# A change to a kernel

A Trainium2 kernel in raw Bass. Each change is traced through the code before it is run; then its result is given, and at the end why.

## The inputs

From the reference program:

~~~python
kernel_name = 'mk_seq_preln_d1_jaxref_r4_3ba65b'
~~~

The reference program's inputs, by name, type and shape:

~~~text
L0_attn_x: float32 [32, 512, 256]
L0_attn_Wq: float32 [256, 256]
L0_attn_bq: float32 [256]
L0_attn_Wk: float32 [256, 256]
L0_attn_bk: float32 [256]
L0_attn_Wv: float32 [256, 256]
L0_attn_bv: float32 [256]
L0_attn_Wo: float32 [256, 256]
L0_attn_bo: float32 [256]
L0_attn_W1: float32 [256, 1024]
L0_attn_b1: float32 [1024]
L0_attn_W2: float32 [1024, 256]
L0_attn_b2: float32 [256]
L0_attn_ln1_w: float32 [256]
L0_attn_ln1_b: float32 [256]
L0_attn_ln2_w: float32 [256]
L0_attn_ln2_b: float32 [256]
L0_ffn_tile_sigs: float32 [8, 32]
L0_ffn_W: float32 [8, 256, 256]
L0_ffn_b: float32 [8, 256]
~~~

## The kernel

This version passes the check below. Parts that the changes do not touch are left out, as marked.

~~~python
from contextlib import ExitStack
import math
import numpy as np
import concourse.bass as bass
from concourse import mybir
F32 = mybir.dt.float32
F32R = mybir.dt.float32r
I32 = mybir.dt.int32
U32 = mybir.dt.uint32
ALU = mybir.AluOpType
ACT = mybir.ActivationFunctionType
AX_X = mybir.AxisListType.X
P = 128
NB, L, D = 32, 512, 256
NT = L // P
KD = D // P
NH, HD = 16, 16
NPAIR = NH // 2
DFF = 1024
NM = DFF // P
NE, DPOS = 8, 32
WINDOW = 128
EPS = 1e-5
SCALE = 1.0 / math.sqrt(HD)
# ... lines 25 to 36 stand in the diff
NUNIT = -(-(-(-(L + NE * (SLOTS - 1)) // SLOTS)) // RUN)
NCOL = (NUNIT + DEPTH) * RUN
TAIL = NUNIT % DEPTH
assert SLOTS * NB == P
# ... lines 41 to 67 stand in the diff
    parts["slot_of_row"] = np.broadcast_to(r // NB, (P, P))
    parts["first_row"] = (L * (r % NB) - 1)[:, None]
# ... lines 70 to 85 left out
def build(nc, x, Wq, bq, Wk, bk, Wv, bv, Wo, bo, W1, b1, W2, b2, ln1_w, ln1_b, ln2_w, ln2_b,
          sigs, We, be, consts, at, scratch, out):
    ctx = ExitStack()
    with ctx:
        def sb(name, shape, dt=F32):
            return ctx.enter_context(nc.sbuf_tensor(name, shape, dt))
        def sem(name):
            return ctx.enter_context(nc.semaphore(name))
        score_bank = [ctx.enter_context(nc.psum_tensor(f"score_bank{i}", [P, 512], F32)) for i in range(4)]
# ... lines 95 to 105 stand in the diff
        wo_l = sb("wo_l", [P, KD, D], F32R)
# ... lines 107 to 109 left out
        qkv_bias = sb("qkv_bias", [P, 6])
# ... lines 111 to 115 left out
        x_in = sb("x_in", [P, NT, D])
        normed = sb("normed", [P, NT, D])
# ... lines 118 to 129 stand in the diff
        probs = sb("probs", [P, 4, 7 * 2 * P])
        ctxT = sb("ctxT", [P, 4, L])
        cn_h = sb("cn_h", [P, KD, L], F32R)
        cn_l = sb("cn_l", [P, KD, L], F32R)
# ... lines 134 to 141 stand in the diff
        stats2 = sb("stats2", [P, NT, 6])
# ... lines 143 to 158 left out
        staged = probs[:, :, :].rearrange("p a b -> p (a b)")
# ... lines 160 to 165 left out
        cst = stage2[:, 0:ncst]
# ... lines 167 to 178 stand in the diff
            s = sem(name)
            PER[id(s)] = n
            return s
        x_loaded = counted("x_loaded", 16)
        x_used = counted("x_used", 1)
# ... lines 184 to 186 left out
        nT_ready = counted("nT_ready", KD)
# ... lines 188 to 209 stand in the diff
        ctx_ready = counted("ctx_ready", 4)
# ... lines 211 to 222 left out
        n2Th_done = counted("n2Th_done", KD)
        n2Tl_done = counted("n2Tl_done", KD)
        up_ready = counted("up_ready", NM)
        gelu_done = counted("gelu_done", NM)
        down_ready = counted("down_ready", 2)
# ... lines 228 to 238 stand in the diff
        aggr2_step = counted("aggr2_step", 1)
        sign_done = sem("sign_done")
        def until(eng, s, b, k):
            eng.wait_ge(s, b * PER[id(s)] + k)
        passed = {"DVE": sem("passed_by_dve"), "Pool": sem("passed_by_pool")}
        def apart(eng, name):
            eng.sem_inc(passed[name], 1)
# ... lines 246 to 280 left out
        BIAS_LO = 32
        all_ones = sb("all_ones", [P, P], F32R)
        unit_cols = RUN * D
        spare = ctxT[:, :, :].rearrange("p a b -> p (a b)")
        rows_in = [v.rearrange("p (j d) -> p j d", j=RUN) for v in
                   [stage2[:, unit_cols * i:unit_cols * (i + 1)] for i in range(4)] +
# ... lines 287 to 293 stand in the diff
                for i in range(2)]
# ... lines 295 to 300 left out
        r_start = route[:, at_small + 116:at_small + 124]
# ... lines 302 to 307 stand in the diff
        def col(v, n):
            return v.rearrange("(m p) -> p m", p=P)
        NLOAD = 19
        x_rows = x.rearrange("b (t p) d -> b p t d", p=P)
# ... lines 312 to 317 left out
        def _(sp):
# ... lines 319 to 326 left out
            sp.dma_start(qkv_bias[:, 0:2], col(bq, 2), allow_slow_non_contiguous=True).then_inc(loaded, 16)
            sp.dma_start(qkv_bias[:, 2:4], col(bk, 2), allow_slow_non_contiguous=True).then_inc(loaded, 16)
            sp.dma_start(qkv_bias[:, 4:6], col(bv, 2), allow_slow_non_contiguous=True).then_inc(loaded, 16)
            sp.dma_start(b1_col[:, :], col(b1, NM), allow_slow_non_contiguous=True).then_inc(loaded, 16)
            for i, v in enumerate((ln1_w, ln1_b, ln2_w, ln2_b)):
                sp.dma_start(ln_col[:, i, :], col(v, KD), allow_slow_non_contiguous=True).then_inc(loaded, 16)
            for row, v in ((bo_row, bo), (b2_row, b2)):
# ... lines 334 to 368 stand in the diff
            for i in range(3):
                sp.dma_start(we_raw[i], We[2 * i:2 * i + 2].rearrange("e (o p) d -> p e o d", p=P))\
                    .then_inc(p2_raw, 16)
            for part in (0, BIAS_LO):
                sp.dma_start(bias_raw[part:part + 1, :], be.rearrange("(a e) o -> a (e o)", a=1))\
                    .then_inc(p2_bias_raw, 16)
            until(sp, ctxq_ready, NB - 1, NT)
            sp.dma_start(we_raw[3], We[6:8].rearrange("e (o p) d -> p e o d", p=P)).then_inc(p2_raw, 16)
            finish(NB - 1, False)
            sp.wait_ge(p2_tr, NE)
            def load_unit(m, i):
                sp.dma_start(rows_in[i], unit_rows[m]).then_inc(p2_load[i], 16)
            for m in range(DEPTH):
                load_unit(m, m)
            with sp.Fori(DEPTH, NUNIT - TAIL, DEPTH) as n0:
                for i in range(DEPTH):
                    sp.wait_ge(p2_out, 2 * n0 + (2 * (i - DEPTH) + P2_LEAD + 2))
                    load_unit(n0 + i, i)
            for i in range(TAIL):
                sp.wait_ge(p2_out, 2 * (NUNIT - TAIL + i - DEPTH) + P2_LEAD + 2)
                load_unit(NUNIT - TAIL + i, i)
            for i in range(DEPTH):
                sp.wait_ge(p2_load[i], 16 * (NUNIT // DEPTH + (1 if i < TAIL else 0)))
        @block.gpsimd
        def _(pool):
            nc.gpsimd.memset(v_ones[:, :, :], 0.0).then_inc(pool_step, 1)
# ... lines 395 to 402 stand in the diff
            nc.gpsimd.memset(scale2[:, :], 0.0).then_inc(ready, 1)
# ... lines 404 to 434 left out
            def residuals(b):
# ... lines 436 to 443 left out
                last.then_inc(x_used, 1)
                until(pool, x_used, b, 1)
                apart(pool, "Pool")
                for t in range(NT):
# ... lines 448 to 454 stand in the diff
                until(pool, y_rows_step, c, 1)
# ... lines 456 to 459 left out
                apart(pool, "Pool")
# ... lines 461 to 467 stand in the diff
                    apart(pool, "Pool")
# ... lines 469 to 471 left out
                    for part, n, sign in ((same, 6, 1), (last, 2, 1), (after, 6, -1)):
                        done = nc.gpsimd.affine_select(
                            out=part, in_=part, compare_op=ALU.is_ge, fill=0.0,
                            base=0 if sign == 1 else WINDOW - P, pattern=[[0, n], [sign, P]],
# ... lines 476 to 481 stand in the diff
# ... lines 482 to 502 left out
            def scatter(n, i):
# ... lines 504 to 507 left out
                for j in range(RUN):
                    nc.gpsimd.indirect_dma_start(
                        out, bass.IndirectOffsetOnAxis(ap=scatter_rows[:, i % 2, j:j + 1].bitcast(U32), axis=0),
                        rows_out[i % 2][:, j, :], None,
                        bounds_check=NB * L - 1, oob_is_err=False).then_inc(p2_scatter[i % 2], 16)
# ... lines 513 to 520 left out
        def _(act):
            act.wait_ge(loaded, 16 * NLOAD)
            nc.scalar.activation(route[0:DPOS, 8:16], route[0:DPOS, 0:NE], ACT.Sign).then_inc(sign_done, 1)
            act.wait_ge(ready, 2)
            def round_banks(c, ready_sem, banks, dst, done_sem):
                for k in range(KD):
# ... lines 527 to 552 stand in the diff
                                     bias=b1_col[:, m:m + 1]).then_inc(gelu_done, 1)
# ... lines 554 to 560 stand in the diff
                    until(act, sT_ready, b, NT * p + kc + 1)
# ... lines 562 to 564 left out
                    nc.scalar.activation(probs[:, p % 4, 4 * P * kc:4 * P * kc + n], score_bank[kc][:, 0:n],
                                         ACT.Exp, scale=SCALE).then_inc(exp_done, 1)
# ... lines 567 to 571 left out
# ... lines 572 to 589 stand in the diff
                    if b is not None and m == MAX_AT:
# ... lines 591 to 641 left out
        def _(dve):
            steps = [0]
            def link(ins):
                steps[0] += 1
                ins.then_inc(dve_step, 1)
                dve.wait_ge(dve_step, steps[0])
            def stats(b):
# ... lines 649 to 659 left out
                nc.vector.tensor_scalar(var1[:, 1, :], mv1[:, :, 1], 1.0 + EPS, EPS * EPS, ALU.mult, ALU.add)\
# ... lines 661 to 670 stand in the diff
                nc.vector.scalar_tensor_tensor(wqkv_l[:, k, :], wqkv_raw[:, k, :], ln_col[:, 0, k:k + 1],
# ... lines 672 to 676 left out
            dve.wait_ge(setup_mm, 1)
            link(nc.vector.tensor_tensor(qkv_bias[:, :], score_bank[0][:, 0:6], qkv_bias[:, :], ALU.add))
            for k in range(KD):
# ... lines 680 to 685 stand in the diff
            link(nc.vector.tensor_copy(r_score, score_bank[3][:, 0:NT * NE].rearrange("p (c e) -> p c e", e=NE)))
# ... lines 687 to 724 left out
            dve.wait_ge(setup_mm, 4)
# ... lines 726 to 732 stand in the diff
                nc.vector.tensor_tensor(lo[:, k, :], banks[k][:, :], hi[:, k, :].bitcast(F32), ALU.subtract)\
                    .then_inc(lo_done, 1)
            def rest_of_banks(c, banks, hi, hi_done, lo, lo_done):
                for k in range(KD):
                    rest_of_bank(c, k, banks, hi, hi_done, lo, lo_done)
            def normalise(c):
                for t in range(NT):
                    until(dve, ctxq_ready, c, t + 1)
                    heads = score_bank[t][:, :].rearrange("p (h w) -> p h w", w=32)
                    nc.vector.reciprocal(inv_sum[:, t, :].unsqueeze(2), heads[:, :, 0:1]).then_inc(inv_step, 1)
                for t in range(NT):
                    heads = score_bank[t][:, :].rearrange("p (h w) -> p h w", w=32)
                    until(dve, inv_step, c, t + 1)
# ... lines 746 to 758 stand in the diff
                                        score_bank[2 + u][:, :],
# ... lines 760 to 762 left out
                for t in range(2 * u, 2 * u + 2):
                    nc.vector.bn_stats(stats2[:, t, :], x2[:, t, :]).then_inc(bn2_step, 1)
            def aggregate2(c):
# ... lines 766 to 770 left out
# ... lines 771 to 782 stand in the diff
                if h in NO_KEYS:
                    nc.vector.memset(score_bank[2 * (h % 2)][:, 0:P], MASKED).then_inc(no_keys, 1)
                    until(dve, no_keys, b, NO_KEYS.index(h) + 1)
                    apart(dve, "DVE")
                for u in range(2):
                    keys = score_bank[2 * (h % 2) + u][:, :].rearrange("p (t k) -> p t k", t=2)
                    nc.vector.copy_predicated(keys[:, :, 0:P - 1],
                                              wraps[:, 0:P - 1].unsqueeze(1).broadcast_to([P, 2, P - 1]),
                                              keys[:, :, P + 1:2 * P]).then_inc(merged, 1)
                for u in range(2):
                    keys = score_bank[2 * (h % 2) + u][:, :].rearrange("p (t k) -> p t k", t=2)
                    until(dve, merged, b, 2 * h + u + 1)
                    last = nc.vector.tensor_reduce(row_max[:, 2 * u:2 * u + 2, h], keys[:, :, 0:P + 1], AX_X, ALU.max)
# ... lines 796 to 817 stand in the diff
            def save_ctx(b, g):
                until(dve, ctx_ready, b, g + 1)
                nc.vector.tensor_copy(ctxT[:, g, :], mix_bank[g % 2][:, :]).then_inc(ctx_saved, 1)
            def bias_rows():
                dve.wait_ge(p2_bias_raw, 32)
                dve.wait_ge(p2_zeroed, 1)
                for part in (0, BIAS_LO):
                    nc.vector.tensor_copy(bias_parts[part:part + 1, :], bias_raw[part:part + 1, :]).then_inc(p2_bias, 1)
                dve.wait_ge(p2_bias, 2)
                lo_row = slice(BIAS_LO, BIAS_LO + 1)
                nc.vector.tensor_tensor(bias_parts[lo_row, :], bias_raw[lo_row, :], bias_parts[lo_row, :].bitcast(F32),
# ... lines 829 to 868 stand in the diff
# ... lines 869 to 937 left out
        def _(pe):
# ... lines 939 to 965 left out
            last.then_inc(setup_mm, 1)
            pe.wait_ge(setup_dve, 3)
# ... lines 968 to 976 stand in the diff
            def transpose_rows(src, banks, ready_sem):
# ... lines 978 to 987 left out
            def context_to_rows(c):
                until(pe, ctx_saved, c, 4)
                for t in range(NT):
                    for g in range(4):
# ... lines 992 to 1016 stand in the diff
                    for k in range(KD):
                        last = nc.tensor.transpose(mix_bank[k][:, P * t:P * t + P], ctxn[:, t, P * k:P * k + P],
# ... lines 1019 to 1033 stand in the diff
                    cols = slice(P * (2 * u + s), P * (2 * u + s) + P)
# ... lines 1035 to 1059 stand in the diff
                elif h >= 2:
                    until(pe, max_done, b, h - 1)
                p = h // 2
                for t in range(NT):
# ... lines 1064 to 1071 stand in the diff
                    until(pe, n2_ready, c, t + 1)
# ... lines 1073 to 1077 left out
            def up(c, m, b):
# ... lines 1079 to 1086 stand in the diff
                split_product(ffn_bank[m % 2][:, :], [
                    (w1_h[:, k, w], w1_l[:, k, w], cn_h[:, k, :], cn_l[:, k, :]) for k in range(KD)
                ]).then_inc(up_ready, 1)
            def max_transposes(b, half):
                until(pe, parts_done, b, half + 1)
# ... lines 1092 to 1098 stand in the diff
                    until(pe, gelu_done, c, NM)
# ... lines 1100 to 1102 left out
                if t % 2 and part == 3:
# ... lines 1104 to 1110 stand in the diff
                    else:
                        until(pe, exp_done, b, NT * (p - 1) + kc + 1)
# ... lines 1113 to 1119 stand in the diff
# ... lines 1120 to 1145 left out
            def iteration(b, c, ahead):
                if b is not None:
                    project_qk(b, 0)
# ... lines 1149 to 1188 stand in the diff
                    for p in range(NPAIR):
# ... lines 1190 to 1260 left out
~~~

## The check

Each version is built for the chip and then run in the instruction-level simulator with its race detector on. The run must end, and the outputs must be finite and agree with the reference within bounds. A version can fail by a data race, a semaphore race, a deadlock, NaN or inf, wrong values, a read of memory that it has not written, or a refusal by the build. The simulator fills memory that was never written with NaN and refuses most reads of bytes that still belong to an earlier tile.

## Change 1, to the kernel above

~~~diff
--- before.py
+++ after.py
@@ -25,12 +25,11 @@
 MASKED = -3.0e38
 LOWEST = float(np.finfo(np.float32).min)
 VW = HD + 1
-MAX_AT = 6
-SCORES_AT = ((0, 0), (0, 1), (0, 2), (0, 3), (1, 0))
+MAX_AT = 5
+SCORES_AT = ((0, 0), (0, 1), (0, 2), (0, 3))
 STATS_AT = 5
-NO_KEYS = (0, 1, 3)
+NO_KEYS = (0, 1)
 DOWN_AT = (0, 0, 1, 2, 2, 4, 6, 7)
-ACT_K = (4,)
 SLOTS = 4
 RUN = 4
 DEPTH = 8
@@ -41,27 +40,15 @@
 EMPTY = float(1 << 20)
 Q_STACK = ("hi", "lo", "hi")
 K_STACK = ("hi", "hi", "lo")
-MAX_ROW = 3 * HD
+BLOCK = 2 * HD
+MAX_ROW = 3 * BLOCK
 def shape_constants():
     r = np.arange(P)
     parts = {}
     parts["ident"] = np.eye(P)
     q, k = r[:, None], r[None, :]
     parts["wraps"] = (k < q).astype(np.float32)
-    for name, stack, part in (("sel_qh", Q_STACK, "hi"), ("sel_ql", Q_STACK, "lo"),
-                              ("sel_kh", K_STACK, "hi"), ("sel_kl", K_STACK, "lo")):
-        m = np.zeros((P, NPAIR // KD, P))
-        for p in range(NPAIR // KD):
-            for par in range(2):
-                for c in range(3):
-                    if stack[c] == part:
-                        for d in range(HD):
-                            m[2 * HD * p + HD * par + d, p, 64 * par + HD * c + d] = 1.0
-        parts[name] = m.reshape(P, -1)
-    kcol = np.zeros((P, 1))
-    for par in range(2):
-        kcol[64 * par + MAX_ROW:64 * par + MAX_ROW + 2] = -1.0
-    parts["minus_one_rows"] = kcol
+    parts["parity"] = np.stack([(r // HD) % 2 == 0, (r // HD) % 2 == 1], 1)
     parts["before"] = (q < k).astype(np.float32)
     parts["ones"] = np.ones((P, P))
     parts["unit_iota"] = np.broadcast_to(np.arange(NCOL), (P, NCOL))
@@ -95,11 +82,10 @@
         ffn_bank = [ctx.enter_context(nc.psum_tensor(f"ffn_bank{i}", [P, 512], F32)) for i in range(2)]
         mix_bank = [ctx.enter_context(nc.psum_tensor(f"mix_bank{i}", [P, 512], F32)) for i in range(2)]
         input_bank = score_bank[0:2]
-        select_bank = [score_bank[0:2] + ffn_bank, ffn_bank + score_bank[2:4]]
         ident = sb("ident", [P, P])
         wraps = sb("wraps", [P, P], U32)
-        sel = {n: sb(n, [P, NPAIR // KD, P], F32R) for n in ("sel_qh", "sel_ql", "sel_kh", "sel_kl")}
-        minus_one_rows = sb("minus_one_rows", [P, 1])
+        parity = sb("parity", [P, 2])
+        q_bias_rows = sb("q_bias_rows", [P, KD, P], F32R)
         wqkv_h = sb("wqkv_h", [P, KD, 3 * D], F32R)
         wqkv_l = sb("wqkv_l", [P, KD, 3 * D], F32R)
         wo_h = sb("wo_h", [P, KD, D], F32R)
@@ -118,12 +104,13 @@
         x1 = sb("x1", [P, NT, D])
         x_b2 = sb("x_b2", [P, NT, D])
         x2 = sb("x2", [P, NT, D])
-        y = sb("y", [P, NT, D])
         ctxn = normed
         nT_h = sb("nT_h", [P, KD, L], F32R)
         nT_l = sb("nT_l", [P, KD, L], F32R)
-        qk_h = sb("qk_h", [P, 2, L], F32R)
-        qk_l = sb("qk_l", [P, 2, L], F32R)
+        q_h = sb("q_h", [P, KD, 2, L], F32R)
+        q_l = sb("q_l", [P, KD, 2, L], F32R)
+        k_h = sb("k_h", [P, KD, L], F32R)
+        k_l = sb("k_l", [P, KD, L], F32R)
         q_pad = sb("q_pad", [P, NPAIR, 2, L], F32R)
         k_stack = sb("k_stack", [P, NPAIR, L], F32R)
         v_ones = sb("v_ones", [P, NT, NH * VW + HD])
@@ -134,8 +121,7 @@
         hidden = sb("hidden", [P, NM, L])
         maxT = sb("maxT", [16, L])
         row_max = sb("row_max", [P, NT, NH])
-        max_parts = sb("max_parts", [P, NT, 2, 2, 2, 4])
-        max_hi = sb("max_hi", [P, NT, 2, 2, 4], F32R)
+        max_parts = sb("max_parts", [P, NT, 2, 2, NH // 2], F32R)
         inv_sum = sb("inv_sum", [P, NT, NH])
         stats1 = sb("stats1", [P, NT, 6])
         mv1 = sb("mv1", [P, NT, 2])
@@ -167,12 +153,12 @@
         assert ncst <= NM * L
         def const(name):
             return cst[:, at[name][0]:at[name][1]]
-        LEAD = 1
         loaded = sem("loaded")
         dve_step = sem("dve_step")
         pool_step = sem("pool_step")
         setup_mm = sem("setup_mm")
         setup_dve = sem("setup_dve")
+        bias_step = sem("bias_step")
         ready = sem("ready")
         PER = {}
         def counted(name, n):
@@ -188,22 +174,19 @@
         nTh_done = counted("nTh_done", KD)
         nTl_done = counted("nTl_done", KD)
         qk_ready = counted("qk_ready", 4)
-        qkh_done = counted("qkh_done", 4)
-        qkl_done = counted("qkl_done", 4)
+        qkh_done = counted("qkh_done", 6)
+        qkl_done = counted("qkl_done", 6)
         v_ready = counted("v_ready", 2)
         v_done = counted("v_done", 2)
-        sel_ready = counted("sel_ready", 2 * NPAIR)
-        qsel_done = counted("qsel_done", NPAIR)
-        ksel_done = counted("ksel_done", NPAIR - len(ACT_K))
-        ksel_by_act = counted("ksel_by_act", len(ACT_K))
+        stacked = [counted(f"stacked{p}", 16 * 6) for p in range(NPAIR)]
         s_ready = counted("s_ready", NH)
         max_done = counted("max_done", NH)
-        no_keys = counted("no_keys", 3)
+        no_keys = counted("no_keys", 2)
         merged = counted("merged", 2 * NH)
         parts_done = counted("parts_done", 2)
         maxT_ready = counted("maxT_ready", 2)
         maxT_done = counted("maxT_done", 2)
-        max_rows = [counted(f"max_rows{i}", 64) for i in range(2)]
+        max_rows = [counted(f"max_rows{i}", 32) for i in range(2)]
         sT_ready = counted("sT_ready", NPAIR * NT)
         exp_done = counted("exp_done", NPAIR * NT)
         probs_ready = counted("probs_ready", NPAIR)
@@ -228,11 +211,11 @@
         y_done = counted("y_done", 2)
         y_stored = counted("y_stored", 16 * NT)
         y_rows_step = counted("y_rows_step", 1)
-        y_free = sem("y_free")
+        STORED = 16 * NT
         inv_step = counted("inv_step", NT)
         bn2_step = counted("bn2_step", NT)
         bn1_step = counted("bn1_step", NT)
-        maxhi_step = counted("maxhi_step", 4)
+        maxhi_step = counted("maxhi_step", 2)
         scale1_step = counted("scale1_step", 1)
         scale2_step = counted("scale2_step", 1)
         aggr1_step = counted("aggr1_step", 1)
@@ -287,7 +270,7 @@
                    [spare[:, 0:unit_cols], spare[:, unit_cols:2 * unit_cols],
                     x_in[:, :, :].rearrange("p t d -> p (t d)"), staged[:, HL + NE * D:HL + NE * D + unit_cols]]]
         assert len(rows_in) == DEPTH
-        rows_out = [y, x2]
+        rows_out = [x_b2, x2]
         unit_normed = [normed, x1]
         p2_banks = [ffn_bank, score_bank[0:2]]
         p2_T = [w2[:, 4 * i:4 * i + 4, :].rearrange("p m d -> p (m d)").rearrange("p (k c) -> p k c", k=KD)
@@ -302,6 +285,8 @@
         r_gexp = route[:, at_small + 124:at_small + 124 + NCOL]
         r_tmp = route[:, at_small + 300:at_small + 300 + NCOL]
         assert 124 + NCOL <= 300 and at_small + 300 + NCOL <= 1024
+        r_bias = staged[:, 6400:6400 + KD * 2 * BIAS_LO].rearrange("p (g c) -> p g c", g=KD)
+        assert 5632 + NT * NCOL <= 6400
         r_int = sb("r_int", [P, 8], I32)
         r_row = staged[:, 5120:5120 + NT * P].rearrange("p (c n) -> p c n", c=NT)
         r_group = staged[:, 5632:5632 + NT * NCOL].rearrange("p (c n) -> p c n", c=NT)
@@ -334,35 +319,44 @@
                 sp.dma_start(row[:, :], v.partition_broadcast(P)).then_inc(loaded, 16)
             sp.dma_start(route[0:DPOS, 0:NE], sigs.rearrange("t p -> p t"), allow_slow_non_contiguous=True).then_inc(loaded, 16)
             sp.dma_start(ident[:, :], consts[:, at["ident"][0]:at["ident"][1]]).then_inc(loaded, 16)
-            def attention(b, ahead):
+            def stack(b, p):
+                g, rows = p // 4, slice(BLOCK * (p % 4), BLOCK * (p % 4) + BLOCK)
+                until(sp, qkl_done, b, 3 * g + 3)
+                for c in range(3):
+                    at_rows = slice(BLOCK * c, BLOCK * c + BLOCK)
+                    q_part = (q_h, q_l)[Q_STACK[c] == "lo"]
+                    k_part = (k_h, k_l)[K_STACK[c] == "lo"]
+                    sp.dma_start(q_pad[at_rows, p, :, :].bitcast(F32), q_part[rows, g, :, :].bitcast(F32))\
+                        .then_inc(stacked[p], 16)
+                    sp.dma_start(k_stack[at_rows, p, :].bitcast(F32), k_part[rows, g, :].bitcast(F32))\
+                        .then_inc(stacked[p], 16)
+            def attention(b, ahead, stored=None):
                 if ahead:
                     until(sp, x_used, b, 1)
                     sp.dma_start(x_in[:, :, :], x_rows[b + 1]).then_inc(x_loaded, 16)
+                for p in range(NPAIR):
+                    stack(b, p)
+                if stored is not None:
+                    finish(stored, True)
                 for half in range(2):
                     until(sp, maxT_done, b, half + 1)
-                    for par in range(2):
-                        for part in range(2):
-                            row = 64 * par + MAX_ROW + part
-                            src = 8 * par + 4 * part
-                            sp.dma_start(
-                                q_pad[row:row + 1, 4 * half:4 * half + 4, par, :].bitcast(F32),
-                                maxT[src:src + 4, :],
-                            ).then_inc(max_rows[half], 16)
+                    for part in range(2):
+                        row = MAX_ROW + part
+                        sp.dma_start(q_pad[row:row + 1, 4 * half:4 * half + 4, :, :].bitcast(F32),
+                                     maxT[8 * part:8 * part + 8, :]).then_inc(max_rows[half], 16)
             def zero_slots(b):
                 nslots = NUNIT * RUN * SLOTS
                 sp.dma_start(batch_slots[b, 0:nslots], zero_row.broadcast_to([nslots, D])).then_inc(slots_zeroed, 16)
             def finish(c, more):
-                until(sp, y_stored, c, 16 * NT)
-                sp.sem_inc(y_free, 1)
+                until(sp, y_stored, c, 2 * STORED)
                 if more:
                     zero_slots(c + 1)
-            sp.sem_inc(y_free, LEAD)
             attention(0, True)
             zero_slots(0)
-            with sp.Fori(1, NB - 1) as b:
-                attention(b, True)
-                finish(b - 1, True)
-            attention(NB - 1, False)
+            attention(1, True)
+            with sp.Fori(2, NB - 1) as b:
+                attention(b, True, b - 2)
+            attention(NB - 1, False, NB - 3)
             finish(NB - 2, True)
             until(sp, ctx_ready, NB - 1, 4)
             until(sp, x_used, NB - 1, 1)
@@ -395,8 +389,9 @@
             nc.gpsimd.memset(minus_half[:, :, :], -0.5).then_inc(pool_step, 1)
             nc.gpsimd.memset(eps_col[:, :], EPS).then_inc(pool_step, 1)
             nc.gpsimd.memset(all_ones[:, :].bitcast(F32), 1.0).then_inc(pool_step, 1)
-            nc.gpsimd.memset(q_pad[:, :, :, :].bitcast(F32), 0.0).then_inc(pool_step, 1)
-            pool.wait_ge(pool_step, 1)
+            pool.wait_ge(pool_step, 4)
+            nc.gpsimd.memset(k_stack[MAX_ROW:MAX_ROW + 2, :, :].bitcast(F32), -1.0).then_inc(pool_step, 1)
+            pool.wait_ge(pool_step, 5)
             nc.gpsimd.memset(v_ones[:, :, 0:NH * VW].rearrange("p t (h w) -> p t h w", w=VW)[:, :, :, 0:1],
                              1.0).then_inc(pool_step, 1)
             pool.wait_ge(pool_step, 6)
@@ -448,7 +443,7 @@
                     last = nc.gpsimd.tensor_tensor(x1[:, t, :], x1[:, t, :], bo_row[:, :], ALU.add)
                 last.then_inc(x1_ready, 1)
             def next_rows(c):
-                pool.wait_ge(y_free, LEAD + c)
+                until(pool, y_stored, c, STORED)
                 apart(pool, "Pool")
                 nc.gpsimd.tensor_scalar(y_rows[:, :], y_rows[:, :], 1.0, None, ALU.add).then_inc(y_rows_step, 1)
             def store(c):
@@ -461,7 +456,7 @@
                 for t in range(NT):
                     nc.gpsimd.indirect_dma_start(
                         scratch_rows, bass.IndirectOffsetOnAxis(ap=y_rows[:, t:t + 1].bitcast(U32), axis=0),
-                        y[:, t, :], None, bounds_check=NUNIT * RUN * SLOTS * NB - 1, oob_is_err=False).then_inc(y_stored, 16)
+                        x2[:, t, :], None, bounds_check=NUNIT * RUN * SLOTS * NB - 1, oob_is_err=False).then_inc(y_stored, 16)
             def masks(b):
                 for p in range(NPAIR):
                     until(pool, exp_done, b, NT * (p + 1))
@@ -476,6 +471,7 @@
                             channel_multiplier=-sign)
                     done.then_inc(probs_ready, 1)
             pool.wait_ge(pool_step, 6)
+            pool.sem_inc(y_stored, STORED)
             norm1(0)
             pool.wait_ge(ready, 2)
             residuals(0)
@@ -527,26 +523,18 @@
                     until(act, ready_sem, c, k + 1)
                     nc.scalar.activation(dst[:, k, :], banks[k][:, :], ACT.Copy).then_inc(done_sem, 1)
             def qk_hi(b, g):
-                for i in range(2):
-                    until(act, qk_ready, b, 2 * g + i + 1)
-                    nc.scalar.activation(qk_h[:, i, :], ffn_bank[i][:, :], ACT.Identity,
-                                         bias=qkv_bias[:, 2 * i + g:2 * i + g + 1]).then_inc(qkh_done, 1)
-            def values(b):
-                for u in range(2):
-                    until(act, v_ready, b, u + 1)
-                    dst = v_ones[:, 2 * u:2 * u + 2, 0:NH * VW].rearrange("p t (h w) -> p t h w", w=VW)[:, :, :, 1:VW]
-                    nc.scalar.activation(dst, ffn_bank[u][:, :].rearrange("p (t h d) -> p t h d", t=2, d=HD),
-                                         ACT.Copy).then_inc(v_done, 1)
-            def stacks_out(b, pairs):
-                for p in pairs:
-                    until(act, sel_ready, b, 2 * p + 1)
-                    bank = select_bank[p // 4][(2 * p) % 4]
-                    nc.scalar.activation(q_pad[0:64, p, 0, :], bank[0:64, :], ACT.Copy)
-                    nc.scalar.activation(q_pad[64:P, p, 1, :], bank[64:P, :], ACT.Copy).then_inc(qsel_done, 1)
-                    if p in ACT_K:
-                        until(act, sel_ready, b, 2 * p + 2)
-                        nc.scalar.activation(k_stack[:, p, :], select_bank[p // 4][(2 * p + 1) % 4][:, :], ACT.Identity,
-                                             bias=minus_one_rows[:, 0:1]).then_inc(ksel_by_act, 1)
+                until(act, qk_ready, b, 2 * g + 1)
+                for par in range(2):
+                    nc.scalar.activation(q_h[:, g, par, :], ffn_bank[0][:, :], ACT.Copy,
+                                         scale=parity[:, par:par + 1]).then_inc(qkh_done, 1)
+                until(act, qk_ready, b, 2 * g + 2)
+                nc.scalar.activation(k_h[:, g, :], ffn_bank[1][:, :], ACT.Identity,
+                                     bias=qkv_bias[:, 2 + g:3 + g]).then_inc(qkh_done, 1)
+            def values(b, u):
+                until(act, v_ready, b, u + 1)
+                dst = v_ones[:, 2 * u:2 * u + 2, 0:NH * VW].rearrange("p t (h w) -> p t h w", w=VW)[:, :, :, 1:VW]
+                nc.scalar.activation(dst, ffn_bank[u][:, :].rearrange("p (t h d) -> p t h d", t=2, d=HD),
+                                     ACT.Copy).then_inc(v_done, 1)
             def gelu(c, m):
                 until(act, up_ready, c, m + 1)
                 nc.scalar.activation(hidden[:, m, :], ffn_bank[m % 2][:, :], ACT.Gelu_apprx_tanh,
@@ -554,7 +542,7 @@
             def max_out(b, half):
                 until(act, maxT_ready, b, half + 1)
                 if half == 1:
-                    until(act, max_rows[0], b, 64)
+                    until(act, max_rows[0], b, 32)
                 nc.scalar.activation(maxT[:, :], mix_bank[half][0:16, :], ACT.Copy).then_inc(maxT_done, 1)
             def exps(b, p):
                 for kc in range(NT):
@@ -572,18 +560,16 @@
             def iteration(b, c, ahead):
                 if b is not None:
                     qk_hi(b, 0)
-                    values(b)
+                    values(b, 0)
                 if c is not None:
                     round_banks(c, cT_ready, mix_bank, cn_h, cTh_done)
                 if b is None:
                     weights_out()
                 if b is not None:
-                    stacks_out(b, range(0, 4))
+                    values(b, 1)
                     qk_hi(b, 1)
                 if c is not None:
                     round_banks(c, n2T_ready, mix_bank, cn_h, n2Th_done)
-                if b is not None:
-                    stacks_out(b, range(4, NPAIR))
                 for m in range(NM):
                     if c is not None:
                         gelu(c, m)
@@ -661,10 +647,8 @@
                     .then_inc(mv1_ready, 1)
             stats(0)
             dve.wait_ge(loaded, 16 * NLOAD)
-            for n in sel:
-                nc.vector.tensor_copy(sel[n][:, :, :], const(n).rearrange("p (a b) -> p a b", b=P))
             nc.vector.tensor_copy(wraps[:, :], const("wraps"))
-            nc.vector.tensor_copy(minus_one_rows[:, :], const("minus_one_rows"))
+            nc.vector.tensor_copy(parity[:, :], const("parity"))
             for k in range(KD):
                 nc.vector.tensor_scalar(wqkv_h[:, k, :], wqkv_raw[:, k, :], ln_col[:, 0, k:k + 1], None, ALU.mult)
                 link(nc.vector.tensor_scalar(w1_h[:, k, :], w1_raw[:, k, :], ln_col[:, 2, k:k + 1], None, ALU.mult))
@@ -680,6 +664,9 @@
                 last = nc.vector.tensor_scalar(b_wide[:, k, :], const("ones"), qkv_bias[:, 4 + k:5 + k], None, ALU.mult)
             last.then_inc(setup_dve, 1)
             nc.vector.tensor_tensor(b1_col[:, :], score_bank[1][:, 0:NM], b1_col[:, :], ALU.add)
+            link(nc.vector.memset(r_bias, 0.0))
+            for part in (0, BIAS_LO):
+                nc.vector.tensor_copy(r_bias[:, :, part:part + 1], qkv_bias[:, 0:KD].unsqueeze(2))
             def spread(a):
                 return a.unsqueeze(2).broadcast_to([P, NT, NE])
             rank3 = const("expert_rank").rearrange("p (c e) -> p c e", e=NE)
@@ -726,7 +713,18 @@
             nc.vector.tensor_scalar(r_gexp, score_bank[2][:, 0:NCOL], 0.0, EMPTY, ALU.is_equal, ALU.mult)
             link(nc.vector.tensor_scalar(r_tmp, score_bank[2][:, 0:NCOL], const("first_row"), None, ALU.add))
             link(nc.vector.tensor_tensor(row_index[:, :], r_gexp, r_tmp, ALU.add))
-            nc.vector.memset(max_parts[:, :, :, :, :, :], 0.0).then_inc(ready, 1)
+            dve.wait_ge(setup_mm, 5)
+            nc.vector.memset(q_bias_rows[:, :, :].bitcast(F32), 0.0).then_inc(bias_step, 1)
+            dve.wait_ge(bias_step, 1)
+            for part in (0, BIAS_LO):
+                nc.vector.tensor_copy(q_bias_rows[part:part + 1, :, :].rearrange("p g c -> p (g c)"),
+                                      score_bank[3][part:part + 1, 0:KD * P]).then_inc(bias_step, 1)
+            dve.wait_ge(bias_step, 3)
+            lo_row = slice(BIAS_LO, BIAS_LO + 1)
+            nc.vector.tensor_tensor(q_bias_rows[lo_row, :, :].rearrange("p g c -> p (g c)"),
+                                    score_bank[3][lo_row, 0:KD * P],
+                                    q_bias_rows[lo_row, :, :].bitcast(F32).rearrange("p g c -> p (g c)"),
+                                    ALU.subtract).then_inc(ready, 1)
             dve.wait_ge(ready, 2)
             def rest_of_bank(c, k, banks, hi, hi_done, lo, lo_done):
                 until(dve, hi_done, c, k + 1)
@@ -746,13 +744,18 @@
                     nc.vector.tensor_tensor(ctxn[:, t, :].rearrange("p (h d) -> p h d", d=HD), heads[:, :, 1:VW],
                                             inv_sum[:, t, :].unsqueeze(2).broadcast_to([P, NH, HD]), ALU.mult)\
                         .then_inc(ctxn_done, 1)
-            def qk_lo(b, g, i):
-                until(dve, qkh_done, b, 2 * g + i + 1)
-                nc.vector.scalar_tensor_tensor(qk_l[:, i, :], ffn_bank[i][:, :],
-                                               qkv_bias[:, 2 * i + g:2 * i + g + 1],
-                                               qk_h[:, i, :].bitcast(F32), ALU.add, ALU.subtract)\
+            def qk_lo(b, g):
+                for par in range(2):
+                    until(dve, qkh_done, b, 3 * g + par + 1)
+                    nc.vector.scalar_tensor_tensor(q_l[:, g, par, :], ffn_bank[0][:, :], parity[:, par:par + 1],
+                                                   q_h[:, g, par, :].bitcast(F32), ALU.mult, ALU.subtract)\
+                        .then_inc(qkl_done, 1)
+                until(dve, qkh_done, b, 3 * g + 3)
+                nc.vector.scalar_tensor_tensor(k_l[:, g, :], ffn_bank[1][:, :], qkv_bias[:, 2 + g:3 + g],
+                                               k_h[:, g, :].bitcast(F32), ALU.add, ALU.subtract)\
                     .then_inc(qkl_done, 1)
             def after_attention(c, u):
+                until(dve, y_stored, c, STORED)
                 until(dve, x1_ready, c, 1)
                 until(dve, attn_ready, c, u + 1)
                 nc.vector.tensor_tensor(x2[:, 2 * u:2 * u + 2, :].rearrange("p t d -> p (t d)"),
@@ -771,12 +774,6 @@
                 until(dve, aggr2_step, c, 1)
                 nc.vector.tensor_scalar(minus_mean2[:, :], mv2[:, :, 0], -1.0, None, ALU.mult)
                 nc.vector.tensor_scalar(var2[:, :], mv2[:, :, 1], EPS, None, ALU.add).then_inc(mv2_ready, 1)
-            def k_stack_of(b, p):
-                if p in ACT_K:
-                    return
-                until(dve, sel_ready, b, 2 * p + 2)
-                nc.vector.tensor_scalar(k_stack[:, p, :], select_bank[p // 4][(2 * p + 1) % 4][:, :],
-                                        minus_one_rows[:, 0:1], None, ALU.add).then_inc(ksel_done, 1)
             def head_max(b, h):
                 until(dve, s_ready, b, h + 1)
                 apart(dve, "DVE")
@@ -796,22 +793,16 @@
                 last.then_inc(max_done, 1)
             def max_split(b, half):
                 until(dve, max_done, b, 8 * half + 8)
-                src = row_max[:, :, 8 * half:8 * half + 8].rearrange("p t (j a) -> p t a j", a=2)
-                for par in range(2):
-                    nc.vector.tensor_copy(max_hi[:, :, half, par, :], src[:, :, par, :]).then_inc(maxhi_step, 1)
-                for par in range(2):
-                    until(dve, maxhi_step, b, 2 * half + par + 1)
-                    hi = max_hi[:, :, half, par, :].bitcast(F32)
-                    nc.vector.tensor_copy(max_parts[:, :, half, par, 0, :], hi)
-                    last = nc.vector.tensor_tensor(max_parts[:, :, half, par, 1, :], src[:, :, par, :], hi,
-                                                   ALU.subtract)
-                last.then_inc(parts_done, 1)
+                src = row_max[:, :, 8 * half:8 * half + 8]
+                nc.vector.tensor_copy(max_parts[:, :, half, 0, :], src).then_inc(maxhi_step, 1)
+                until(dve, maxhi_step, b, half + 1)
+                nc.vector.tensor_tensor(max_parts[:, :, half, 1, :], src, max_parts[:, :, half, 0, :].bitcast(F32),
+                                        ALU.subtract).then_inc(parts_done, 1)
             def outputs(c, u):
                 if u == 0:
                     until(dve, residual_ready, c, 1)
-                    dve.wait_ge(y_free, LEAD + c)
                 until(dve, down_ready, c, u + 1)
-                nc.vector.tensor_tensor(y[:, 2 * u:2 * u + 2, :].rearrange("p t d -> p (t d)"),
+                nc.vector.tensor_tensor(x2[:, 2 * u:2 * u + 2, :].rearrange("p t d -> p (t d)"),
                                         ffn_bank[u][:, :],
                                         x2[:, 2 * u:2 * u + 2, :].rearrange("p t d -> p (t d)"), ALU.add)\
                     .then_inc(y_done, 1)
@@ -829,40 +820,24 @@
                                         ALU.subtract).then_inc(p2_bias_ready, 1)
             def iteration(b, c, ahead):
                 if b is not None:
-                    qk_lo(b, 0, 0)
-                    qk_lo(b, 0, 1)
+                    qk_lo(b, 0)
                 if c is not None:
                     normalise(c)
                 if c is not None:
                     rest_of_banks(c, mix_bank, cn_h, cTh_done, cn_l, cTl_done)
-                if b is not None:
-                    k_stack_of(b, 0)
-                    k_stack_of(b, 1)
                 if c is not None:
                     after_attention(c, 0)
-                if b is not None:
-                    k_stack_of(b, 2)
-                if c is not None:
                     after_attention(c, 1)
                     aggregate2(c)
-                if b is not None:
-                    k_stack_of(b, 3)
-                else:
+                if b is None:
                     bias_rows()
                 if b is not None:
-                    head_max(b, 0)
-                    qk_lo(b, 1, 0)
-                    qk_lo(b, 1, 1)
-                    head_max(b, 1)
-                    head_max(b, 2)
-                for k in range(KD):
-                    if b is not None:
-                        k_stack_of(b, 4 + k)
-                    if c is not None:
-                        rest_of_bank(c, k, mix_bank, cn_h, n2Th_done, cn_l, n2Tl_done)
-                if b is not None:
-                    for p in range(4 + KD, NPAIR):
-                        k_stack_of(b, p)
+                    qk_lo(b, 1)
+                    for h in range(3):
+                        head_max(b, h)
+                if c is not None:
+                    rest_of_banks(c, mix_bank, cn_h, n2Th_done, cn_l, n2Tl_done)
+                if b is not None:
                     for h in range(3, NH):
                         head_max(b, h)
                         if h == 7:
@@ -968,9 +943,13 @@
             for c in range(NT):
                 last = mm(score_bank[2][:, 0:NCOL], r_row[:, c, :], r_group[:, c, :], start=c == 0, stop=c == NT - 1)
             last.then_inc(setup_mm, 1)
+            for g in range(KD):
+                last = mm(score_bank[3][0:2 * BIAS_LO, P * g:P * g + P], r_bias[:, g, :], ident[:, :], start=True, stop=True)
+            last.then_inc(setup_mm, 1)
             pe.wait_ge(ready, 2)
-            def split_product(out, pairs):
+            def split_product(out, pairs, more=()):
                 terms = [(a[0], a[2]) for a in pairs] + [(a[1], a[2]) for a in pairs] + [(a[0], a[3]) for a in pairs]
+                terms += more
                 for i, (lhsT, rhs) in enumerate(terms):
                     last = mm(out, lhsT, rhs, start=i == 0, stop=i == len(terms) - 1)
                 return last
@@ -992,25 +971,18 @@
                         last = nc.tensor.transpose(score_bank[t][:, P * g:P * g + P], ctxT[:, g, P * t:P * t + P],
                                                    ident[:, :])
                     last.then_inc(ctxq_ready, 1)
-            def until_stacks(b, i, n):
-                by_act = sum(p < n for p in ACT_K)
-                if i == 0:
-                    until(pe, qsel_done, b, n)
-                else:
-                    until(pe, ksel_done, b, n - by_act)
-                    if by_act:
-                        until(pe, ksel_by_act, b, by_act)
             def project_qk(b, g):
                 if g == 0:
                     until(pe, nTh_done, b, KD)
                     until(pe, nTl_done, b, KD)
                 for i in range(2):
                     if g == 1:
-                        until_stacks(b, i, 4)
+                        until(pe, v_done, b, i + 1)
                     w = slice(D * i + P * g, D * i + P * g + P)
                     split_product(ffn_bank[i][:, :], [
                         (wqkv_h[:, k, w], wqkv_l[:, k, w], nT_h[:, k, :], nT_l[:, k, :]) for k in range(KD)
-                    ]).then_inc(qk_ready, 1)
+                    ], [(q_bias_rows[:, g, :], all_ones[:, :].unsqueeze(1).broadcast_to([P, NT, P]))] if i == 0 else []
+                    ).then_inc(qk_ready, 1)
             def context_transposes(c):
                 for t in range(NT):
                     until(pe, ctxn_done, c, t + 1)
@@ -1019,15 +991,14 @@
                                                    ident[:, :])
                         if t == NT - 1:
                             last.then_inc(cT_ready, 1)
-            def project_v(b):
-                for u in range(2):
-                    until(pe, qkl_done, b, u + 1)
-                    for s in range(2):
-                        c = slice(P * (2 * u + s), P * (2 * u + s) + P)
-                        last = split_product(ffn_bank[u][:, D * s:D * s + D], [
-                            (nT_h[:, k, c], nT_l[:, k, c], wqkv_h[:, k, 2 * D:], wqkv_l[:, k, 2 * D:])
-                            for k in range(KD)])
-                    last.then_inc(v_ready, 1)
+            def project_v(b, u):
+                until(pe, qkl_done, b, u + 2)
+                for s in range(2):
+                    c = slice(P * (2 * u + s), P * (2 * u + s) + P)
+                    last = split_product(ffn_bank[u][:, D * s:D * s + D], [
+                        (nT_h[:, k, c], nT_l[:, k, c], wqkv_h[:, k, 2 * D:], wqkv_l[:, k, 2 * D:])
+                        for k in range(KD)])
+                last.then_inc(v_ready, 1)
             def project_out(c, u):
                 until(pe, cTl_done, c, KD)
                 for s in range(2):
@@ -1035,25 +1006,9 @@
                     last = split_product(score_bank[2 + u][:, D * s:D * s + D], [
                         (cn_h[:, k, cols], cn_l[:, k, cols], wo_h[:, k, :], wo_l[:, k, :]) for k in range(KD)])
                 last.then_inc(attn_ready, 1)
-            def stacks(b, p):
-                if p % 4 == 0:
-                    until(pe, qkl_done, b, p // 2 + 2)
-                elif p == 1:
-                    until(pe, v_done, b, 2)
-                elif p == 5:
-                    until(pe, max_done, b, 2)
-                for i in range(2):
-                    if p % 4 >= 2:
-                        until_stacks(b, i, p - 1)
-                    bank = select_bank[p // 4][(2 * p + i) % 4]
-                    h, l = (("sel_qh", "sel_ql"), ("sel_kh", "sel_kl"))[i]
-                    mm(bank[:, :], sel[h][:, p % 4, :], qk_h[:, i, :], start=True, stop=False)
-                    mm(bank[:, :], sel[l][:, p % 4, :], qk_l[:, i, :], start=False, stop=True)\
-                        .then_inc(sel_ready, 1)
             def scores(b, h, c):
-                if h == 0 or h == 3:
-                    until_stacks(b, 0, NPAIR if h else 3)
-                    until_stacks(b, 1, NPAIR if h else 3)
+                if h % 2 == 0:
+                    until(pe, stacked[h // 2], b, 16 * 6)
                 if h == 1:
                     if c is not None:
                         until(pe, x2_done, c, 2)
@@ -1064,8 +1019,8 @@
                     bank = score_bank[2 * (h % 2) + t // 2]
                     c0 = 2 * P * (t % 2)
                     lo = P if t == 0 else 0
-                    last = mm(bank[:, c0 + lo:c0 + 2 * P], q_pad[:, p, h % 2, P * t:P * t + P],
-                              k_stack[:, p, P * (t - 1) + lo:P * (t + 1)], start=True, stop=True)
+                    last = mm(bank[:, c0 + lo:c0 + 2 * P], q_pad[0:MAX_ROW, p, h % 2, P * t:P * t + P],
+                              k_stack[0:MAX_ROW, p, P * (t - 1) + lo:P * (t + 1)], start=True, stop=True)
                 last.then_inc(s_ready, 1)
             def n2_transposes(c):
                 for t in range(NT):
@@ -1079,8 +1034,7 @@
                 if m == 0:
                     until(pe, n2Tl_done, c, KD)
                     if b is not None:
-                        until_stacks(b, 0, NPAIR - 1)
-                        until_stacks(b, 1, NPAIR - 1)
+                        until(pe, qkl_done, b, 6)
                 elif m >= 2:
                     until(pe, gelu_done, c, m - 1)
                 w = slice(P * m, P * m + P)
@@ -1092,7 +1046,7 @@
                 for t in range(NT):
                     last = nc.tensor.transpose(
                         mix_bank[half][0:16, P * t:P * t + P],
-                        max_parts[:, t, half, :, :, :].rearrange("p a b c -> p (a b c)"), ident[:, :])
+                        max_parts[:, t, half, :, :].bitcast(F32).rearrange("p a h -> p (a h)"), ident[:, :])
                 last.then_inc(maxT_ready, 1)
             def down(c, t, part):
                 if t == 0 and part == 0:
@@ -1104,7 +1058,7 @@
                     last.then_inc(down_ready, 1)
             def scores_T(b, p):
                 if p % 4 == 0:
-                    until(pe, max_rows[p // 4], b, 64)
+                    until(pe, max_rows[p // 4], b, 32)
                 for kc in range(NT):
                     if p == 0:
                         until(pe, max_done, b, NH - 1 + kc // 2)
@@ -1113,7 +1067,7 @@
                     q1 = min(P * (kc + 2), L)
                     n = q1 - P * kc
                     mm(score_bank[kc][:, 0:2 * n].rearrange("p (h q) -> p h q", h=2),
-                       k_stack[:, p, P * kc:P * kc + P], q_pad[:, p, :, P * kc:q1],
+                       k_stack[0:MAX_ROW + 2, p, P * kc:P * kc + P], q_pad[0:MAX_ROW + 2, p, :, P * kc:q1],
                        start=True, stop=True).then_inc(sT_ready, 1)
             def context(b, g):
                 until(pe, probs_ready, b, 2 * g + 2)
@@ -1149,40 +1103,35 @@
                 if c is not None:
                     context_to_rows(c)
                 if b is not None:
-                    project_v(b)
+                    project_v(b, 0)
                 if c is not None:
                     context_transposes(c)
                 if b is not None:
-                    stacks(b, 0)
-                    stacks(b, 1)
-                for u in range(2):
-                    if c is not None:
-                        project_out(c, u)
-                    if b is not None:
-                        stacks(b, 2 + u)
+                    project_v(b, 1)
+                if c is not None:
+                    project_out(c, 0)
+                    project_out(c, 1)
                 if b is None:
                     weights()
                 if b is not None:
-                    scores(b, 0, c)
-                    scores(b, 1, c)
                     project_qk(b, 1)
-                    scores(b, 2, c)
+                    for h in range(3):
+                        scores(b, h, c)
                 if c is not None:
                     n2_transposes(c)
                 if b is not None:
-                    for p in range(4, NPAIR):
-                        stacks(b, p)
+                    scores(b, 3, c)
                 for m in range(NM):
                     if c is not None:
                         up(c, m, b)
                     if b is not None:
-                        scores(b, 3 + m, c)
+                        scores(b, 4 + m, c)
                     if b is not None and m == MAX_AT:
                         max_transposes(b, 0)
                 for t in range(2):
                     for part in range(4):
                         if b is not None and (t, part) in SCORES_AT:
-                            scores(b, 11 + SCORES_AT.index((t, part)), c)
+                            scores(b, 12 + SCORES_AT.index((t, part)), c)
                         if c is not None:
                             down(c, t, part)
                 if b is not None:
~~~

### Trace

1. Hunks in order.
- Constants: `MAX_AT` 5, four `SCORES_AT` entries, `NO_KEYS = (0, 1)`, `ACT_K` gone, `BLOCK = 32`, `MAX_ROW = 96`. `sel_*` and `minus_one_rows` give way to `parity`.
- Buffers: `sel`, `y`, `qk_h/qk_l`, `max_hi` leave. `q_h/q_l/k_h/k_l`, `q_bias_rows` enter. `max_parts` becomes F32R.
- Semaphores: `stacked[p]` (96 per trip) and `bias_step` added; `sel_ready`, `qsel_done`, `ksel_*`, `y_free` removed. `qkh_done/qkl_done` count 6, `max_rows` 32, `y_stored` takes a credit of 64.
- SP: `stack` DMAs, new max-row DMAs, `finish` now called for two trips back.
- Pool: `q_pad` memset replaced by a memset of `k_stack[96:98]`; stores read `x2`.
- ACT, DVE, PE: new split, order and waits; the q bias enters through a matmul.
- Phase 2: `rows_out[0]` is `x_b2`.

2. Is `q_pad` read unwritten now that its memset is gone? `scores` reads rows `0:MAX_ROW`, 0 to 95. `stack` writes rows 0-31, 32-63 and 64-95 for both parities, and `k_stack` likewise. `scores_T` reads `0:MAX_ROW + 2`; rows 96 and 97 come from the max DMAs in `q_pad` and the -1.0 memset in `k_stack`. Rows 98 to 127 are read by neither. Nothing unwritten is touched.

3. Pool counting: `v_ones`, `minus_half`, `eps_col`, `all_ones` make 4, `k_stack` 5, the ones column 6. The waits for 4, 5 and 6 fit. The `k_stack` memset starts at partition 96. `scale2` raises `ready` after the wait for 6, so `ready >= 2` covers both `all_ones` and the -1 rows for PE.

4. Stack counts. Three `c` values times two DMAs times 16 is 96. For b=0, `until(pe, stacked[0], 0, 96)` waits 96; b=1 waits 192; b=31 waits 3072. A partial count is ambiguous, but all six are required, and the next trip's DMAs wait for `qkl_done` of that trip, which follows PE's wait. That agrees with the Trainium skill on DMA semaphores, where only the full total tells that all data landed.

5. Does `stack(b, p)` overwrite `q_pad` under `scores_T(b-1)`? It waits `qkl_done(b, 3g+3)`, which follows `qkh_done`, `qk_ready`, and PE's `project_qk(b, g)`, after the earlier trip's `scores_T`. The Trainium skill's TensorE page states that matmuls complete in program order. The reverse hazard, `q_h` rewritten under the DMA read, is closed by PE having waited on every `stacked[0..7]` before the next `qk_ready`.

6. PSUM `ffn_bank`. Per group g, `qkl_done` gives q parity 0, q parity 1, then k. `project_v(b, 0)` waits 2, so bank 0 is free; `project_v(b, 1)` waits 3, so bank 1 is free. `project_qk(b, 1)` waits `v_done` i+1 per bank. `up` at m=0 waits 6. Each reuse has its reader's increment.

7. `score_bank`. `scores(0)` uses banks 0 and 1, whose context rows `normalise` read before the `ctxn_done` that PE awaited. `scores(1)` uses banks 2 and 3 after `x2_done(c, 2)`. Later heads wait `max_done` h-1. With selection no longer overwriting banks 2 and 3 between heads, the masked columns need one memset per bank, so heads 0 and 1 suffice. Heads covered: 0-2, 3, 4-11, 12-15, all sixteen.

8. Values. `q_h[:, g, par]` is the bias-carrying product masked by parity; a block of 32 rows is one pair, so k can hold both heads. hi·hi, lo·hi and hi·lo match the stacks. Max rows: `max_parts` flattened is 8·part + head; `maxT[8*part:8*part+8]` lands as (pair, parity), the head order, 4096 elements each side.

9. Bias. `r_bias` columns 0 and 32 hold q bias; multiplied with `ident` they yield rows 0 and 32 in `score_bank[3]`. Hi and lo rows are formed under `bias_step` 1 and 3, then `ready`. The added term sums hi + lo over `all_ones`. The bank's earlier `r_score` read is linked on DVE; that it precedes `setup_dve` 3 rests on left-out lines, though that increment appears to come later. `r_bias` spans 6400 to 6528 of 7168 columns; NCOL is (34+8)·4 = 168, so 5632+672 = 6304 passes the assert. The broadcast rhs is [128, 4, 128] against a flat 512-column output: equal element counts; the Trainium skill does not say the ranks must agree.

10. Does `y_stored` race, with the Pool's credit and DMA increments on it? c=0: `after_attention` waits 64, the credit alone, since store(0) follows `y_done(0)`. c=1 waits 128, credit plus store 0. c=31 waits 2048. A store of c+1 cannot start before DVE has seen store c complete. `finish(c)` waits c·64+128, which includes store c. In place, `outputs` writes `x2` after `residual_ready`, and `after_attention` rewrites it after the stores.

11. Can moving `finish` deadlock? Trip b=2 does `finish(0)`, zeroing slots 1, which store(1) needs in the same iteration. Group 1 of `stack(b)` already follows `after_attention(b-1)`, hence store b-2. The last trips zero NB-2 and NB-1. No circular wait there.

12. `attention` still waits `x_used(b)` before the first stack, and scores now need that stack. Would Pool raise `x_used(b)` only after scores of b? The Pool iteration order is left out. `x1` is freed by `after_attention(b-1)`, which needs no stack, so residuals can run early; no cycle is printed.

13. ACT and DVE order: `values(0)`, rounding, `values(1)`, `qk_hi(1)` follow PE's order. At m=5 PE has issued heads up to 9, so `parts_done` for heads 0-7 can arrive; `max_out(0)` follows gelu 5, while `up(6)` needs only gelu 4. No cycle.

14. Space. Removed: 8192+4+4096+8192+768 = 21252 bytes. Added: 8+1024+16384+8192+512 = 26120. Growth is 4868 bytes. The full total cannot be formed because declarations are left out. Reconstructed sizes of the visible names put the earlier version near 213 KB per partition and this one near 218 KB, against about 208 KiB usable and 224 KiB active. The passing version already seems to stand at or above about 208 KiB, so that figure does not decide a refusal.

15. Weighing. No missing wait, count mismatch or wrong layout was found. The riskiest new access is the stack DMA into `q_pad`, closed by `until(sp, qkl_done, b, 3 * g + 3)` and `until(pe, stacked[h // 2], b, 16 * 6)`. What stays open is space, then the Pool order. The forecast is a pass.

Verdict before the run: it passes the check (chance of passing: 70 in 100).

### Result

The version failed with a data race.

~~~text
PsumBankConflict: PSUM bank conflict (core 0): DVE READ(ffn_bank0) and the earlier Activation READ(ffn_bank0) both use PSUM bank 4, partitions 0-31, and nothing orders them: the earlier instruction is Activation instruction #5 and engine DVE is only synchronized with Activation instructions through #4.
Prior Instruction I-1072 : ACT Activation out=[dt.float32r@q_h_set+512:[[2048, 128], [1, 512]]] in=[dt.float32@ffn_bank0_set:[[512, 128], [1, 512]], 0, dt.float32@parity_set+1:[[2, 128], [1, 1]], 0] func=ActivationFunctionType.Copy  update:S[qkh_done]++1
Current Instruction I-1982 : DVE TensorScalarPtr wait:S[qkh_done]>=1 out=[dt.float32r@q_l_set:[[2048, 128], [1, 512]]] in=[dt.float32@ffn_bank0_set:[[512, 128], [1, 512]], dt.float32@parity_set:[[2, 128], [1, 1]], dt.float32@q_h_set:[[2048, 128], [1, 512]]] op0=AluOpType.mult reverse0=False op1=AluOpType.subtract reverse1=False apply_transpose=False is_tensor_scalar_addr=False is_scalar_tensor_tensor=True is_tensor_tensor_scan=False negate_second_output=False  update:S[qkl_done]++1
~~~

## Trying a fix

The message names bank 4, partitions 0-31: DVE reads `ffn_bank0` for `q_l`, parity 0, while Activation instruction #5 reads it for `q_h`, parity 1. DVE's `qkh_done>=1` orders it only behind Activation through #4. `qk_hi` now reads `ffn_bank[0]` twice, each read raising `qkh_done`; `qk_lo` waits `3 * g + par + 1`, so at g=0 the first wait passes after one read. Bytes agree, but two engines reading one PSUM bank and quadrant collide. At g=1 the same slip waits for 4 where 5 is needed. The repair must hold both DVE reads until both ACT reads end: count `3 * g + 2`. The k read waits `3 * g + 3`, behind ACT's only `ffn_bank[1]` read, and stays. Changing the wait keeps both splits and all counts.

~~~diff
--- before.py
+++ after.py
@@ -747,5 +747,5 @@
             def qk_lo(b, g):
                 for par in range(2):
-                    until(dve, qkh_done, b, 3 * g + par + 1)
+                    until(dve, qkh_done, b, 3 * g + 2)
                     nc.vector.scalar_tensor_tensor(q_l[:, g, par, :], ffn_bank[0][:, :], parity[:, par:par + 1],
                                                    q_h[:, g, par, :].bitcast(F32), ALU.mult, ALU.subtract)\
~~~

After count 2 or 5 within a trip, ACT has finished both parities and next reads only `ffn_bank[1]`; it returns to bank 0 after PE has seen `qkl_done`. No increment changes, and ACT's two activations need nothing from DVE between them, so no cycle arises. The build already went through, which settles space. The remaining risk is a second fault hidden by this early one, in the `x2` stores, the `finish` order or left-out Pool lines. Chance of passing: 77 in 100.

The patched version stopped with an error in the simulator.

~~~text
RuntimeError: Attempt to update semaphore #159 y_stored in software dma but it must start at 0 and instead its value is 64
~~~

### A second try, on top of the first

The bank conflict is gone and a fault that it hid now shows. The message: a software DMA must update `y_stored` from 0 and finds 64. `pool.sem_inc(y_stored, STORED)` puts 16·4 = 64 there before the first `indirect_dma_start` of `store(0)`. The Trainium skill's DMA page also wants a DMA's semaphore at 0 on first use. The change moved the old credit from `y_free`, a plain semaphore, onto the stores' own. The repair drops the credit and lowers every printed wait by 64: Pool and DVE from c·64 + 64 to c·64, SP's `finish` from c·64 + 128 to c·64 + 64. Each still counts the same stores, so `y_free` need not return. `stacked` and `max_rows` carry no printed credit.

~~~diff
--- before.py
+++ after.py
@@ -349,5 +349,5 @@
                 sp.dma_start(batch_slots[b, 0:nslots], zero_row.broadcast_to([nslots, D])).then_inc(slots_zeroed, 16)
             def finish(c, more):
-                until(sp, y_stored, c, 2 * STORED)
+                until(sp, y_stored, c, STORED)
                 if more:
                     zero_slots(c + 1)
@@ -444,5 +444,5 @@
                 last.then_inc(x1_ready, 1)
             def next_rows(c):
-                until(pool, y_stored, c, STORED)
+                until(pool, y_stored, c, 0)
                 apart(pool, "Pool")
                 nc.gpsimd.tensor_scalar(y_rows[:, :], y_rows[:, :], 1.0, None, ALU.add).then_inc(y_rows_step, 1)
@@ -472,5 +472,4 @@
                     done.then_inc(probs_ready, 1)
             pool.wait_ge(pool_step, 6)
-            pool.sem_inc(y_stored, STORED)
             norm1(0)
             pool.wait_ge(ready, 2)
@@ -756,5 +755,5 @@
                     .then_inc(qkl_done, 1)
             def after_attention(c, u):
-                until(dve, y_stored, c, STORED)
+                until(dve, y_stored, c, 0)
                 until(dve, x1_ready, c, 1)
                 until(dve, attn_ready, c, u + 1)
~~~

All increments now come from the stores: at c=1 DVE and Pool wait for 64, store 0; at c=31 for 1984; `finish(31)` for 2048. At c=0 the waits ask for 0 and pass at once, as the credit let them. Stores of c still follow DVE's wait, so no increment races a wait. A left-out use of `y_stored` that counts the credit is unlikely, since the kernel before had none. A later fault past `store(0)` remains possible. Chance of passing: 80 in 100.

The patched version passed the check.

The pass confirms both repairs together: the bank conflict no longer stops the run, and `y_stored` now counts the stores alone. No left-out line proved to need the credit. Both faults are cured, though the patched version was not run on a chip. Given up is only VectorE's parity-0 read beside ScalarE's parity-1 read, the overlap at fault. The second trip of the parity loop repeats a wait already met.

## Why change 1 failed

The first fault is decided by the Trainium skill's PSUM page: two engines may not use one bank and 32-partition quadrant together, even when both only read. Before the change `qk_hi` read each bank once per group, and `until(dve, qkh_done, b, 2 * g + i + 1)` waited for exactly that read.

A run on a chip would go wrong if the reads overlap, which the failing order allows. The PSUM page measured ScalarE-read against VectorE-read raising `PSUM_COLLISION` on every execute, with readers mostly getting wrong data. This kernel was not run on a chip.

The second fault is decided by the rule on the DMA page: a DMA's semaphore must stand at 0 when a DMA first uses it. Before the change the credit went to `y_free`, which SP raised with `sem_inc`, and the printed lines raise `y_stored` by the stores alone.

The trace in hindsight. Step 6 stopped short at "Each reuse has its reader's increment." That holds for PE's overwrites, which is all that it checked; it never paired the two readers of `ffn_bank[0]`, where a wait for the needed `q_h` half does not order the bank.

Step 13 checked the order of ACT and DVE work for cycles, not bank use, so it missed the pair too. Step 10 passed the `y_stored` credit: its counts for c=0, 1 and 31 fit the waits as written, but it asked only whether increments race, not what value the first store's DMA would find. The second run showed that fault, which the bank conflict had hidden.

Step 15 then reported that no missing wait was found, left only space and the Pool order open, and forecast a pass; that forecast was false. Step 14 left space open; the first message already comes from a simulated run, so the build did not refuse the kernel for space.

To carry over. When a change adds an access to a PSUM bank that a second engine also uses, check that each access of the one engine is ordered, before or after, against each access of the other in the same bank and 32-partition quadrant, reads included. A wait for the read that produced an operand does not order a later read by the same engine. When a change moves a credit onto a semaphore that a software DMA increments, check that the semaphore still stands at 0 when a software DMA first uses it.
